# A change to a kernel

A Trainium2 kernel in Tile for eight cores. Each change is traced through the code before it is run; then its result is given, and at the end why.

## The inputs

From the reference program:

~~~python
kernel_name = 'mk_flamingo_gated_d1_seqx_r4_c5076e'
~~~

The reference program's inputs, by name, type and shape, before any split over the cores:

~~~text
x: bfloat16 [64, 128, 256]
ctx_1024: bfloat16 [64, 128, 256]
mask_Bx1x1xS2_ff0: bfloat16 [64, 1, 1, 128]
g_xattn: bfloat16 [1]
g_ffn: bfloat16 [1]
L0_xattn_Wq: bfloat16 [256, 256]
L0_xattn_bq: bfloat16 [256]
L0_xattn_Wkv: bfloat16 [256, 512]
L0_xattn_bkv: bfloat16 [512]
L0_xattn_Wp: bfloat16 [256, 256]
L0_xattn_bp: bfloat16 [256]
L0_ffn_Wg: bfloat16 [256, 8]
L0_ffn_bg: bfloat16 [8]
L0_ffn_W1: bfloat16 [8, 256, 512]
L0_ffn_b1: bfloat16 [8, 512]
L0_ffn_W2: bfloat16 [8, 512, 256]
L0_ffn_b2: bfloat16 [8, 256]
~~~

## The kernel

This version passes the check below.

~~~python
import numpy as np
import concourse.bass as bass
import concourse.tile as tile
from concourse import mybir
BF = mybir.dt.bfloat16
F32 = mybir.dt.float32
U32 = mybir.dt.uint32
I32 = mybir.dt.int32
ACT = mybir.ActivationFunctionType
ALU = mybir.AluOpType
AX = mybir.AxisListType
SHARD = ("core_a", "core_b", "hbm")
B, S, D, H, NE, HID = 8, 128, 256, 16, 8, 512
NG, GB = 2, 4
CAP = GB * S
NX = 7
ROWS = NE * CAP + 128
RW = D + 2
def input_shard_spec():
    return {
        "x": (SHARD, None, None),
        "ctx_1024": (SHARD, None, None),
        "mask_Bx1x1xS2_ff0": (SHARD, None, None, None),
    }
def kernel(tc, ins, outs):
    nc = tc.nc
    x, ctx = ins["x"], ins["ctx_1024"]
    mask = ins["mask_Bx1x1xS2_ff0"]
    out = outs[0]
    wq, wkv, wp = ins["L0_xattn_Wq"], ins["L0_xattn_Wkv"], ins["L0_xattn_Wp"]
    bq, bkv, bp = ins["L0_xattn_bq"], ins["L0_xattn_bkv"], ins["L0_xattn_bp"]
    wg, bg = ins["L0_ffn_Wg"], ins["L0_ffn_bg"]
    w1, b1, w2, b2 = ins["L0_ffn_W1"], ins["L0_ffn_b1"], ins["L0_ffn_W2"], ins["L0_ffn_b2"]
    eye = nc.inline_tensor(np.eye(128, dtype=np.float32), name="c_eye")
    p = np.arange(128)
    sel_np = np.zeros((128, 4, 128), np.float32)
    for i in range(4):
        sel_np[p % 32 == i, i, :] = 1.0
    tri_np = (p[:, None] < p[None, :]).astype(np.float32)
    sel_c = nc.inline_tensor(np.concatenate([sel_np.reshape(128, 512), tri_np], 1), name="c_sel")
    e_ = np.arange(NE)
    i_ = np.arange(NX)
    kc_np = np.concatenate([
        CAP * e_, e_, (np.ones((NE, 1)) * (S * (1 + np.arange(3)))[None, :]).ravel(),
        (e_[None, :] <= e_[:, None]).astype(np.float32).ravel(),
        (i_[:, None] * np.ones((1, NE))).ravel(), S + S * i_]).astype(np.float32)
    NK = kc_np.size
    kc_c = nc.inline_tensor(np.tile(kc_np[None, :], (128, 1)), name="c_k")
    xg = [nc.dram_tensor("xg%d" % g, [ROWS, RW], BF) for g in range(NG)]
    yg = [nc.dram_tensor("yg%d" % g, [2 * GB * S, D], BF) for g in range(NG)]
    import contextlib
    with contextlib.ExitStack() as st:
        cp = st.enter_context(tc.tile_pool(name="const", bufs=1))
        wk = st.enter_context(tc.tile_pool(name="work", bufs=3))
        sm = st.enter_context(tc.tile_pool(name="small", bufs=6))
        fk_ = st.enter_context(tc.tile_pool(name="ffn", bufs=3))
        ps = st.enter_context(tc.tile_pool(name="ps", bufs=2, space=bass.MemoryType.PSUM))
        def misc(shape, dt):
            return ps.tile(shape, dt, tag="mi", name="mi", bufs=3)
        xs = cp.tile([128, B, D], BF, name="xs")
        cs = cp.tile([128, B, D], BF, name="cs")
        wq_s = cp.tile([128, 2, D], BF, name="wq_s")
        wkv_s = cp.tile([128, 2, 2 * D], BF, name="wkv_s")
        wp_s = cp.tile([128, 2, D], BF, name="wp_s")
        def load_x(lo, hi):
            nc.sync.dma_start(xs[:, lo:hi], x[lo:hi].rearrange("b s d -> s b d"))
            nc.scalar.dma_start(cs[:, lo:hi], ctx[lo:hi].rearrange("b s d -> s b d"))
        load_x(0, 2)
        nc.sync.dma_start(wq_s[:], wq[:, :].rearrange("(t p) n -> p t n", p=128))
        nc.scalar.dma_start(wkv_s[:], wkv[:, :].rearrange("(t p) n -> p t n", p=128))
        load_x(2, 4)
        nc.sync.dma_start(wp_s[:], wp[:, :].rearrange("(t p) n -> p t n", p=128))
        load_x(4, 8)
        ident = cp.tile([128, 128], BF, name="ident")
        nc.gpsimd.dma_start(ident[:], eye[:, :])
        gx = cp.tile([128, 2], BF, name="gx")
        nc.gpsimd.dma_start(gx[:, 0:1], ins["g_xattn"][:].unsqueeze(0).to_broadcast([128, 1]))
        nc.gpsimd.dma_start(gx[:, 1:2], ins["g_ffn"][:].unsqueeze(0).to_broadcast([128, 1]))
        brow = cp.tile([1, 2, D], BF, name="brow")
        nc.gpsimd.dma_start(brow[:, 0], bq[:].unsqueeze(0))
        nc.gpsimd.dma_start(brow[:, 1], bkv[0:D].unsqueeze(0))
        orow = cp.tile([128, B, S], BF, name="orow")
        nc.gpsimd.memset(orow[:], 1.0)
        nc.gpsimd.dma_start(orow[1:2], mask.rearrange("b o q k -> (o q) b k"))
        brp = cp.tile([128, 2, 4, 4, 32], BF, name="brp")
        nc.gpsimd.memset(brp[:], 0.0)
        nc.gpsimd.memset(brp[0:2, 1, :, :, 16:17], 4.0)
        nc.gpsimd.memset(brp[0:1, 0, :, :, 16:17], 1.0)
        nc.gpsimd.memset(brp[0:1, 1, :, :, 16:17], 0.0)
        selt = cp.tile([128, 5, 128], BF, name="selt")
        nc.gpsimd.dma_start(selt[:], sel_c[:, :].rearrange("p (h k) -> p h k", h=5))
        selk, tri = selt[:, 0:4], selt[:, 4]
        bvc = cp.tile([128, 2], BF, name="bvc")
        bp_r = cp.tile([1, D], BF, name="bp_r")
        wg_s = cp.tile([128, 2, NE], BF, name="wg_s")
        bg_r = cp.tile([1, NE], BF, name="bg_r")
        b2b = cp.tile([128, NE, D], BF, name="b2b")
        kc = cp.tile([128, NK], F32, name="kc")
        iota_s, iota_8 = kc[:, 0:8], kc[:, 8:16]
        thr = kc[0:1, 16:40].rearrange("p (e m) -> p e m", e=NE)
        tri8 = kc[0:1, 40:104].rearrange("p (e f) -> p e f", e=NE)
        iota_i = kc[0:1, 104:160].rearrange("p (i e) -> p i e", i=NX)
        base_i = kc[0:1, 160:167]
        b1_c = cp.tile([128, NE, 4], BF, name="b1_c")
        w1_s = cp.tile([128, NE, 2, HID], BF, name="w1_s")
        w2_s = cp.tile([128, NE, 4, D], BF, name="w2_s")
        wu = cp.tile([128, 512], BF, name="wu")
        nc.vector.memset(wu[:], 0.0)
        ones = cp.tile([128, 128], BF, name="ones")
        nc.vector.memset(ones[:], 1.0)
        bpt = cp.tile([128, D], BF, name="bpt")
        nc.vector.memset(bpt[:], 0.0)
        tgd = cp.tile([1, 1], F32, name="tgd")
        nc.scalar.activation(tgd[:], ones[0:1, 0:1], ACT.Tanh)
        mhalf = cp.tile([128, 2], F32, name="mhalf")
        nc.gpsimd.memset(mhalf[:], -0.5)
        wqp = cp.tile([128, 2, 4, 4, 32], BF, name="wqp")
        wkp = cp.tile([128, 2, 4, 4, 32], BF, name="wkp")
        nc.vector.memset(wkp[:], 0.0)
        nc.vector.memset(wqp[:], 0.0)
        mneg = cp.tile([128, 3, 128], BF, name="mneg")
        nc.vector.memset(mneg[:], 0.0)
        for t in range(2):
            nc.gpsimd.tensor_copy(brp[0:1, t, :, :, 0:16],
                                  brow[:, t].rearrange("p (r i d) -> p i r d", r=4, i=4))
        def pad_weights(w, src):
            for t in range(2):
                nc.vector.tensor_copy(w[:, t, :, :, 0:16],
                                      src(t).rearrange("p (r i d) -> p i r d", r=4, i=4))
        tg = cp.tile([128, 2], F32, name="tg")
        nc.scalar.activation(tg[:], gx[:], ACT.Tanh)
        wv_s = cp.tile([128, 2, D], BF, name="wv_s")
        x2a = cp.tile([128, B, D], F32, name="x2a")
        zf = cp.tile([128, 11, RW], BF, name="zf")
        nc.vector.memset(zf[:], 0.0)
        nc.vector.memset(zf[:, :, D:RW].bitcast(I32), 1 << 20)
        xr = cp.tile([128, B, 2, RW], BF, name="xr")
        c02 = cp.tile([128, GB, 8], F32, name="c02")
        m8a = cp.tile([128, B, 8], F32, name="m8a")
        i8a = cp.tile([128, B, 8], U32, name="i8a")
        ga = cp.tile([128, B, 2], F32, name="ga")
        yb = cp.tile([128, B, D], BF, name="yb")
        msum = [cp.tile([128, NE], BF, name="msum%d" % b) for b in range(B)]
        lga = cp.tile([128, B, NE], F32, name="lga")
        va = [cp.tile([128, H, 17], BF, name="va%d" % k) for k in range(5)]
        for k in range(5):
            nc.gpsimd.memset(va[k][:, :, 16:17], 1.0)
        NB = {}
        def warm(n):
            wps = misc([128, 512], F32)
            for _ in range(n):
                nc.tensor.matmul(wps[:], wu[:, 0:128], wu[:], start=True, stop=True)
        def ln1(g):
            st6 = sm.tile([128, 2, 6], F32, tag="l1st", name="st6")
            mv = sm.tile([128, 2, 2], F32, tag="l1mv", name="mv")
            rs = sm.tile([128, 2], F32, tag="l1rs", name="rs")
            xn = wk.tile([128, 2, D], BF, tag="xn", name="xn")
            for k in range(2):
                nc.vector.bn_stats(st6[:, k], xs[:, 2 * g + k])
            for k in range(2):
                nc.vector.bn_aggr(mv[:, k], st6[:, k])
            nc.gpsimd.tensor_scalar_add(rs[:], mv[:, :, 1], 1e-5)
            nc.gpsimd.tensor_tensor(rs[:], rs[:], mhalf[:, 0:2], ALU.pow)
            NB["mv", g], NB["rs", g], NB["xn", g] = mv, rs, xn
        def ln1b(g):
            mv, rs, xn = NB["mv", g], NB["rs", g], NB["xn", g]
            for k in range(2):
                nc.vector.tensor_scalar(xn[:, k], xs[:, 2 * g + k], mv[:, k, 0:1], rs[:, k:k + 1],
                                        ALU.subtract, ALU.mult)
        def alloc(g):
            for nm in ("xT", "cT"):
                NB[nm, g] = wk.tile([128, 2, 2, 128], BF, tag=nm, name=nm)
            for nm in ("QT", "KT"):
                NB[nm, g] = wk.tile([128, 4, 256], BF, tag=nm, name=nm)
        def tr(g, which):
            tp = misc([128, 2, 2, 128], BF)
            for k in range(2):
                src = cs[:, 2 * g + k] if which == "cT" else NB["xn", g][:, k]
                for t in range(2):
                    nc.tensor.transpose(tp[:, t, k], src[:, t * 128:(t + 1) * 128], ident[:])
            if g == 0:
                nc.vector.tensor_copy(NB[which, g][:], tp[:])
            else:
                nc.scalar.copy(NB[which, g][:], tp[:])
        def proj(g, ii, which):
            p_ = ps.tile([128, 2, 256], F32, tag="big", name="p_", bufs=3)
            w, src, c = (wkp, "cT", 1) if which == "KT" else (wqp, "xT", 0)
            for i in range(2):
                for t in range(2):
                    nc.tensor.matmul(p_[:, i], w[:, t, 2 * ii + i], NB[src, g][:, t], start=(t == 0), stop=False)
                nc.tensor.matmul(p_[:, i], brp[:, c, 2 * ii + i], orow[:, 2 * g:2 * g + 2], start=False, stop=True)
            nc.scalar.copy(NB[which, g][:, 2 * ii:2 * ii + 2], p_[:])
        def vlog(b, b3):
            vl = misc([128, D + NE], F32)
            if b < 8:
                g, k = b // 2, b % 2
                for t in range(2):
                    nc.tensor.matmul(vl[:, 0:D], NB["cT", g][:, t, k], wv_s[:, t], start=(t == 0), stop=(t == 1))
            if b3 >= 0:
                lg = vl[:, D:D + NE]
                for t in range(2):
                    nc.tensor.matmul(lg, NB["x2T", b3][:, t], wg_s[:, t], start=(t == 0), stop=False)
                nc.tensor.matmul(lg, ones[0:1, 0:128], bg_r[:], start=False, stop=True)
                nc.vector.tensor_copy(lga[:, b3], lg)
            if b < 8:
                nc.scalar.copy(va[b % 5][:, :, 0:16], vl[:, 0:D].rearrange("p (h d) -> p h d", h=H))
        def qk(b):
            g, k = b // 2, b % 2
            return NB["QT", g], NB["KT", g], slice(k * 128, (k + 1) * 128)
        def s1_mm(b, rp):
            QT, KT, sl = qk(b)
            s1 = [ps.tile([128, 4, 128], F32, tag="s1", name="s1") for _ in range(2)]
            for i in range(4):
                for rr in range(2):
                    r = rp * 2 + rr
                    pr = slice(32 * r, 32 * r + 32)
                    nc.tensor.matmul(s1[rr][:, i], QT[pr, i, sl], KT[pr, i, sl],
                                     start=True, stop=True, tile_position=(32 * r, 0))
            NB["s1", b, rp] = s1
        def mx(b, rp, rr):
            r = rp * 2 + rr
            NB['mx'] = nc.vector.tensor_reduce(mneg[:, b % 3, 32 * r:32 * r + 4], NB["s1", b, rp][rr][:], AX.X, ALU.max, negate=True)
        def mtr(b):
            mtp = misc([128, 128], BF)
            nc.tensor.transpose(mtp[:], mneg[:, b % 3], ident[:])
            mt = wk.tile([128, 128], BF, tag="mt", name="mt")
            nc.vector.tensor_copy(mt[:], mtp[:])
            NB["mt", b] = mt
            NB["pt", b] = wk.tile([128, 4, 4, 128], BF, tag="pt", name="pt")
        def s2_mm(b, rp):
            QT, KT, sl = qk(b)
            mt = NB["mt", b]
            s2 = [ps.tile([128, 4, 128], F32, tag="big", name="s2", bufs=3) for _ in range(2)]
            for i in range(4):
                for rr in range(2):
                    r = rp * 2 + rr
                    pr = slice(32 * r, 32 * r + 32)
                    nc.tensor.matmul(s2[rr][:, i], KT[pr, i, sl], QT[pr, i, sl],
                                     start=True, stop=False, tile_position=(32 * r, 0))
                for rr in range(2):
                    r = rp * 2 + rr
                    pr = slice(32 * r, 32 * r + 32)
                    nc.tensor.matmul(s2[rr][:, i], selk[pr, i], mt[pr, :],
                                     start=False, stop=True, tile_position=(32 * r, 0))
            for rr in range(2):
                r = rp * 2 + rr
                nc.scalar.activation(NB["pt", b][:, r], s2[rr][:], ACT.Exp, scale=0.25)
        def av(b):
            pt, vb = NB["pt", b], va[b % 5]
            o = misc([128, H, 17], F32)
            for h in range(H):
                nc.tensor.matmul(o[:, h], pt[:, h // 4, h % 4], vb[:, h], start=True, stop=True)
            rec = sm.tile([128, H, 1], F32, tag="rec", name="rec")
            nc.vector.reciprocal(rec[:], o[:, :, 16:17])
            a = wk.tile([128, H, 16], BF, tag="a", name="a")
            nc.vector.tensor_tensor(a[:], o[:, :, 0:16], rec[:].to_broadcast([128, H, 16]), ALU.mult)
            NB["a", b] = a
        def atr(b):
            af = NB["a", b][:].rearrange("p h d -> p (h d)")
            atp = misc([128, 2, 128], BF)
            for t in range(2):
                nc.tensor.transpose(atp[:, t], af[:, t * 128:(t + 1) * 128], ident[:])
            at = wk.tile([128, 2, 128], BF, tag="at", name="at")
            nc.scalar.copy(at[:], atp[:])
            NB["at", b] = at
        def pjx(b):
            at = NB["at", b]
            pj = misc([128, D], F32)
            nc.tensor.matmul(pj[:], ones[:, 0:128], bpt[:], start=True, stop=False)
            for t in range(2):
                nc.tensor.matmul(pj[:], at[:, t], wp_s[:, t], start=False, stop=(t == 1))
            nc.vector.tensor_tensor(x2a[:, b], pj[:], xs[:, b], ALU.add)
            st6 = sm.tile([128, 6], F32, tag="l2st", name="st6")
            mv = sm.tile([128, 2], F32, tag="l2mv", name="mv")
            rs = sm.tile([128, 1], F32, tag="l2rs", name="rs")
            nc.vector.bn_stats(st6[:], x2a[:, b])
            nc.vector.bn_aggr(mv[:], st6[:])
            nc.gpsimd.tensor_scalar_add(rs[:], mv[:, 1:2], 1e-5)
            nc.gpsimd.tensor_tensor(rs[:], rs[:], mhalf[:, 0:1], ALU.pow)
            nmr = sm.tile([128, 1], F32, tag="l2nm", name="nmr")
            nc.gpsimd.tensor_scalar(nmr[:], mv[:, 0:1], rs[:], -1.0, ALU.mult, ALU.mult)
            NB["l2", b] = rs, nmr
        def ln2b(b):
            rs, nmr = NB["l2", b]
            nc.scalar.activation(xr[:, b, 0, 0:D], x2a[:, b], ACT.Identity, bias=nmr[:], scale=rs[:])
            nc.gpsimd.tensor_copy(xr[:, b, 1, 0:D], xr[:, b, 0, 0:D])
        def x2tr(b):
            tp = misc([128, 2, 128], BF)
            for t in range(2):
                nc.tensor.transpose(tp[:, t], xr[:, b, 0, t * 128:(t + 1) * 128], ident[:])
            x2T = wk.tile([128, 2, 128], BF, tag="x2T", name="x2T")
            nc.scalar.copy(x2T[:], tp[:])
            NB["x2T", b] = x2T
        def route(b):
            G, first = b // GB, b % GB == 0
            nc.vector.max_with_indices(m8a[:, b], i8a[:, b], lga[:, b])
            if2 = sm.tile([128, 2], F32, tag="if2", name="if2")
            nc.gpsimd.tensor_copy(if2[:], i8a[:, b, 0:2])
            mk = sm.tile([128, 2, NE], BF, tag="mk", name="mk")
            nc.vector.tensor_tensor(mk[:], iota_8.unsqueeze(1).to_broadcast([128, 2, NE]),
                                    if2[:].unsqueeze(2).to_broadcast([128, 2, NE]), ALU.is_equal)
            nc.gpsimd.tensor_tensor(msum[b][:], mk[:, 0], mk[:, 1], ALU.add)
            pp = misc([128, NE], F32)
            nc.tensor.matmul(pp[:], tri, msum[b][:], start=True, stop=first)
            for q in range(G * GB, b):
                nc.tensor.matmul(pp[:], ones[:], msum[q][:], start=False, stop=(q == b - 1))
            qs = sm.tile([128, NE], F32, tag="qs", name="qs")
            nc.vector.tensor_tensor(qs[:], pp[:], iota_s, ALU.add)
            mq = sm.tile([128, 2, NE], F32, tag="mq", name="mq")
            nc.vector.tensor_tensor(mq[:], mk[:], qs[:].unsqueeze(1).to_broadcast([128, 2, NE]), ALU.mult)
            pos = sm.tile([128, 2], F32, tag="pos", name="pos")
            nc.vector.tensor_reduce(pos[:], mq[:], AX.X, ALU.add)
            posi = sm.tile([128, 2], U32, tag="posi", name="posi")
            nc.vector.tensor_copy(posi[:], pos[:])
            for k in range(2):
                i = nc.gpsimd.indirect_dma_start(
                    out=xg[G][:, :], out_offset=bass.IndirectOffsetOnAxis(ap=posi[:, k:k + 1], axis=0),
                    in_=xr[:, b, k], in_offset=None, bounds_check=ROWS - 1, oob_is_err=False)
                ii = i.ins if hasattr(i, "ins") else i
                for q in NB.setdefault(("sc", G), []):
                    tc.declare_no_dep(ii, q.name, reason="every row has a place of its own")
                NB["sc", G].append(ii)
        def plan(G):
            tot = misc([128, NE], F32)
            for q in range(GB):
                nc.tensor.matmul(tot[:], ones[:], msum[G * GB + q][:], start=(q == 0), stop=(q == GB - 1))
            nt = sm.tile([1, NE], F32, tag="pl_n", name="nt")
            nc.vector.tensor_copy(nt[:], tot[0:1])
            cm = sm.tile([1, NE, 3], F32, tag="pl_c", name="cm")
            nc.vector.tensor_tensor(cm[:], nt[:].unsqueeze(2).to_broadcast([1, NE, 3]), thr, ALU.is_gt)
            xe = sm.tile([1, NE], F32, tag="pl_x", name="xe")
            nc.vector.tensor_reduce(xe[:], cm[:], AX.X, ALU.add)
            ce = sm.tile([1, NE, NE], F32, tag="pl_ce", name="ce")
            nc.vector.tensor_tensor(ce[:], xe[:].unsqueeze(1).to_broadcast([1, NE, NE]), tri8, ALU.mult)
            cu = sm.tile([1, NE], F32, tag="pl_cu", name="cu")
            nc.vector.tensor_reduce(cu[:], ce[:], AX.X, ALU.add)
            ge = sm.tile([1, NX, NE], F32, tag="pl_ge", name="ge")
            nc.vector.tensor_tensor(ge[:], iota_i, cu[:].unsqueeze(1).to_broadcast([1, NX, NE]), ALU.is_ge)
            ei = sm.tile([1, NX], F32, tag="pl_ei", name="ei")
            nc.vector.tensor_reduce(ei[:], ge[:], AX.X, ALU.add)
            nc.vector.tensor_tensor(ge[:], ge[:], xe[:].unsqueeze(1).to_broadcast([1, NX, NE]), ALU.mult)
            st_ = sm.tile([1, NX], F32, tag="pl_st", name="st_")
            nc.vector.tensor_reduce(st_[:], ge[:], AX.X, ALU.add)
            rw = sm.tile([1, NX], F32, tag="pl_rw", name="rw")
            nc.vector.scalar_tensor_tensor(rw[:], ei[:], float(CAP), base_i, ALU.mult, ALU.add)
            nc.vector.scalar_tensor_tensor(rw[:], st_[:], -float(S), rw[:], ALU.mult, ALU.add)
            pi = sm.tile([1, 2, NX], I32, tag="pl_pi", name="pi")
            nc.vector.tensor_scalar_min(pi[:, 0], rw[:], float(NE * CAP))
            nc.vector.tensor_scalar_min(pi[:, 1], ei[:], float(NE - 1))
            NB["plan", G] = pi
        def gates(G):
            gb = slice(G * GB, (G + 1) * GB)
            d8 = sm.tile([128, GB, 8], F32, tag="d8", name="d8")
            nc.gpsimd.tensor_tensor(d8[:], m8a[:, gb], m8a[:, gb, 0:1].to_broadcast([128, GB, 8]), ALU.subtract)
            nc.gpsimd.tensor_tensor(d8[:], c02[:], d8[:], ALU.pow)
            z = sm.tile([128, GB], F32, tag="z", name="z")
            nc.vector.tensor_reduce(z[:], d8[:], AX.X, ALU.add)
            dn = sm.tile([128, GB], F32, tag="dn", name="dn")
            nc.vector.tensor_reduce(dn[:], d8[:, :, 0:2], AX.X, ALU.add)
            nc.vector.scalar_tensor_tensor(dn[:], z[:], 1e-9, dn[:], ALU.mult, ALU.add)
            nc.vector.reciprocal(dn[:], dn[:])
            nc.vector.tensor_scalar_mul(dn[:], dn[:], tg[:, 1:2])
            nc.vector.tensor_tensor(ga[:, gb], d8[:, :, 0:2], dn[:].unsqueeze(2).to_broadcast([128, GB, 2]), ALU.mult)
        def ffn_load(G, n):
            t = {}
            t["xt"] = fk_.tile([128, RW], BF, tag="xt", name="xt", bufs=6)
            if n < NE:
                nc.sync.dma_start(t["xt"][:], xg[G][n * CAP:n * CAP + 128, :])
                t["w1"], t["w2"], t["b2"] = w1_s[:, n], w2_s[:, n], b2b[:, n]
            else:
                pi = NB["plan", G]
                i = n - NE
                rv = nc.sync.value_load(pi[0:1, 0, i:i + 1], min_val=0, max_val=NE * CAP)
                ev = nc.sync.value_load(pi[0:1, 1, i:i + 1], min_val=0, max_val=NE - 1)
                nc.sync.dma_start(t["xt"][:], xg[G][bass.ds(rv, 128), :])
                w1d = fk_.tile([128, 2, HID], BF, tag="w1d", name="w1d", bufs=3)
                w2d = fk_.tile([128, 4, D], BF, tag="w2d", name="w2d", bufs=3)
                b1d = fk_.tile([1, HID], BF, tag="b1d", name="b1d", bufs=3)
                b2d = fk_.tile([128, D], BF, tag="b2d", name="b2d", bufs=3)
                nc.sync.dma_start(w1d[:], w1[bass.ds(ev, 1)].rearrange("e (t p) n -> p (e t) n", p=128))
                nc.sync.dma_start(b1d[:], b1[bass.ds(ev, 1), :])
                nc.sync.dma_start(w2d[:], w2[bass.ds(ev, 1)].rearrange("e (t p) n -> p (e t) n", p=128))
                nc.sync.dma_start(b2d[:], b2[bass.ds(ev, 1), :].to_broadcast([128, D]))
                t["w1"], t["w2"], t["b2"], t["b1"] = w1d, w2d, b2d[:], b1d
            NB["f", G, n] = t
        def ffn_t(G, n):
            t = NB["f", G, n]
            tp = misc([128, 2, 128], BF)
            for c in range(2):
                nc.tensor.transpose(tp[:, c], t["xt"][:, c * 128:(c + 1) * 128], ident[:])
            t["xT"] = fk_.tile([128, 2, 128], BF, tag="fxT", name="fxT", bufs=3)
            nc.vector.tensor_copy(t["xT"][:], tp[:])
        def ffn_1(G, n):
            t = NB["f", G, n]
            h = ps.tile([128, 4, 128], F32, tag="big", name="h", bufs=3)
            for m in range(4):
                dyn = n >= NE
                if dyn:
                    nc.tensor.matmul(h[:, m], t["b1"][0:1, m * 128:(m + 1) * 128], ones[0:1, :], start=True, stop=False)
                for c in range(2):
                    nc.tensor.matmul(h[:, m], t["w1"][:, c, m * 128:(m + 1) * 128], t["xT"][:, c],
                                     start=(c == 0 and not dyn), stop=(c == 1))
            t["hT"] = fk_.tile([128, 4, 128], BF, tag="fhT", name="fhT", bufs=3)
            if dyn:
                nc.scalar.activation(t["hT"][:], h[:], ACT.Gelu)
            else:
                for m in range(4):
                    nc.scalar.activation(t["hT"][:, m], h[:, m], ACT.Gelu, bias=b1f[:, n, m:m + 1])
        def ffn_2(G, n):
            t = NB["f", G, n]
            y = ps.tile([128, D], F32, tag="s1", name="y")
            for m in range(4):
                nc.tensor.matmul(y[:], t["hT"][:, m], t["w2"][:, m], start=(m == 0), stop=(m == 3))
            yt = fk_.tile([128, D], BF, tag="fyt", name="fyt", bufs=4)
            nc.vector.tensor_tensor(yt[:], y[:], t["b2"], ALU.add)
            i = nc.gpsimd.indirect_dma_start(
                out=yg[G][:, :], out_offset=bass.IndirectOffsetOnAxis(ap=t["xt"][:, D:RW].bitcast(U32), axis=0),
                in_=yt[:], in_offset=None, bounds_check=2 * GB * S - 1, oob_is_err=False)
            ii = i.ins if hasattr(i, "ins") else i
            for q in NB.setdefault(("sy", G), []):
                tc.declare_no_dep(ii, q.name, reason="every result has a place of its own")
            NB["sy", G].append(ii)
        def bulk(gate):
            ds = []
            for G in range(NG):
                for c in range(3):
                    ds.append(nc.sync.dma_start(xg[G][c * 1408:(c + 1) * 1408, :].rearrange("(p a) d -> p a d", p=128), zf[:]))
                if G == 0:
                    for e in range(NE):
                        for dst, src in ((w1_s, w1), (w2_s, w2)):
                            ds.append(nc.sync.dma_start(dst[:, e], src[e].rearrange("(t p) n -> p t n", p=128)))
                    ds.append(nc.sync.dma_start(b2b[:], b2[:, :].unsqueeze(0).to_broadcast([128, NE, D])))
            for d in ds:
                tc.add_manual_dep(d.ins if hasattr(d, "ins") else d, gate.name,
                                  mybir.DependencyInfo(mybir.DependencyClass.Sync, mybir.DependencyReason.DATA),
                                  reason="behind the first loads")
        NT = NE + NX
        def ffn_steps(G):
            for k in range(NT + 2):
                if k < NT:
                    ffn_t(G, k)
                if 0 <= k - 1 < NT:
                    ffn_1(G, k - 1)
                if 0 <= k - 2 < NT:
                    ffn_2(G, k - 2)
                yield
        def combine(b):
            G, l = b // GB, b % GB
            yl = fk_.tile([128, 2, D], BF, tag="yl", name="yl", bufs=4)
            nc.sync.dma_start(yl[:], yg[G][l * 2 * S:(l + 1) * 2 * S, :].rearrange("(p k) d -> p k d", k=2))
            ac = fk_.tile([128, D], F32, tag="ac", name="ac", bufs=2)
            nc.vector.scalar_tensor_tensor(ac[:], yl[:, 0], ga[:, b, 0:1], x2a[:, b], ALU.mult, ALU.add)
            nc.vector.scalar_tensor_tensor(yb[:, b], yl[:, 1], ga[:, b, 1:2], ac[:], ALU.mult, ALU.add)
        ET = mybir.EngineType
        with tc.manual_schedule(engines={ET.PE, ET.Activation, ET.DVE, ET.Pool}):
            alloc(0)
            alloc(1)
            pad_weights(wkp, lambda t: wkv_s[:, t, 0:D])
            warm(9)
            ln1(0)
            tr(0, "cT")
            warm(4)
            pad_weights(wqp, lambda t: wq_s[:, t])
            ln1b(0)
            nc.gpsimd.tensor_scalar_mul(wv_s[:], wkv_s[:, :, D:2 * D], tg[:, 0:1])
            for ii in range(2):
                proj(0, ii, "KT")
            warm(3)
            tr(0, "xT")
            warm(3)
            for ii in range(2):
                proj(0, ii, "QT")
            warm(3)
            vlog(0, -1)
            tr(1, "cT")
            ln1(1)
            nc.gpsimd.dma_start(bvc[:], bkv[D:2 * D].rearrange("(t p) -> p t", p=128))
            nc.gpsimd.dma_start(bp_r[:], bp[:].unsqueeze(0))
            nc.gpsimd.dma_start(wg_s[:], wg[:, :].rearrange("(t p) n -> p t n", p=128))
            nc.gpsimd.dma_start(bg_r[:], bg[:].unsqueeze(0))
            nc.gpsimd.iota(xr[:, :, :, D:RW].bitcast(I32).rearrange("p b k o -> p b (k o)"),
                           pattern=[[2 * S, B], [1, 2]], base=0, channel_multiplier=2)
            for G in range(1, NG):
                nc.gpsimd.tensor_scalar_add(
                    xr[:, G * GB:(G + 1) * GB, :, D:RW].bitcast(I32), xr[:, G * GB:(G + 1) * GB, :, D:RW].bitcast(I32),
                    -2 * S * GB * G)
            nc.gpsimd.memset(c02[:], float(np.exp(0.2)))
            nc.gpsimd.dma_start(kc[:], kc_c[:, :])
            nc.gpsimd.dma_start(b1_c[:], b1[:, :].rearrange("e (m p) -> p e m", p=128))
            b1f = cp.tile([128, NE, 4], F32, name="b1f")
            nc.gpsimd.tensor_copy(b1f[:], b1_c[:])
            for j in range(12):
                g = j // 2 + 1
                fk = g < 4 and j % 2 == 0
                fq = g < 4 and j % 2 == 1
                q1, q2, q3, q4 = (0 <= j - d < 8 for d in (1, 2, 3, 4))
                if j < 8:
                    s1_mm(j, 0)
                    mx(j, 0, 0)
                    if j == 0:
                        bulk(NB["mx"].ins if hasattr(NB["mx"], "ins") else NB["mx"])
                if q1:
                    mtr(j - 1)
                if q3:
                    ln2b(j - 3)
                if q2:
                    av(j - 2)
                if fq:
                    proj(g, 0, "QT")
                if j < 2:
                    warm(4 - 2 * j)
                if j < 8:
                    mx(j, 0, 1)
                if q1:
                    s2_mm(j - 1, 0)
                if fk:
                    proj(g, 0, "KT")
                    ln1b(g)
                if fq:
                    proj(g, 1, "QT")
                if j < 8:
                    s1_mm(j, 1)
                    mx(j, 1, 0)
                if q2:
                    atr(j - 2)
                if q1:
                    s2_mm(j - 1, 1)
                if j < 8:
                    mx(j, 1, 1)
                if j < 7 or q4:
                    vlog(j + 1, j - 4 if q4 else -1)
                if j < 2:
                    warm(4 - 2 * j)
                if fk:
                    proj(g, 1, "KT")
                    tr(g, "xT")
                if j % 2 == 1 and g + 1 < 4:
                    alloc(g + 1)
                    tr(g + 1, "cT")
                    ln1(g + 1)
                if j == 1:
                    bps = misc([1, D], F32)
                    for t in range(2):
                        nc.tensor.matmul(bps[:], bvc[:, t:t + 1], wp_s[:, t], start=(t == 0), stop=False)
                    nc.tensor.matmul(bps[:], ones[0:1, 0:1], bp_r[:], start=False, stop=True)
                    nc.vector.tensor_scalar_mul(bpt[0:1], bps[:], tg[0:1, 0:1])
                if q2:
                    pjx(j - 2)
                if q3:
                    x2tr(j - 3)
                if q4:
                    route(j - 4)
                if j == 7:
                    plan(0)
                    gates(0)
                if j >= 8:
                    for _ in range(3):
                        next(steps)
                if j == 7:
                    for n in range(NT):
                        ffn_load(0, n)
                    steps = ffn_steps(0)
            plan(1)
            gates(1)
            for n in range(NT):
                ffn_load(1, n)
            for _ in steps:
                pass
            for b in range(GB):
                combine(b)
            for _ in ffn_steps(1):
                pass
            for b in range(GB, B):
                combine(b)
        every = cp.tile([128, 8, B * D], BF, name="every")
        with tc.collective(replica_groups=[list(range(8))], shared_outs=[every[:]], sems=1) as cc:
            (recv,) = cc.sems
            cc.remote_dma_broadcast_einops(every[:], yb[:].rearrange("p b d -> p (b d)"),
                                           remote_sem=recv, repeat="R p f -> S p R f")
            cc.wait_inc(recv, 16, acquire=[every[:]])
        nc.sync.dma_start(out[:, :, :].rearrange("(r b) s d -> s r b d", r=8),
                          every[:].rearrange("p r (b d) -> p r b d", b=B))
~~~

## The check

Each version is built for the chip and then run in the instruction-level simulator with its race detector on. The run must end, and the outputs must be finite and agree with the reference within bounds. A version can fail by a data race, a semaphore race, a deadlock, NaN or inf, wrong values, a read of memory that it has not written, or a refusal by the build. The simulator fills memory that was never written with NaN and refuses most reads of bytes that still belong to an earlier tile. Tile gives a tile its slot at its first write; tiles of one tag take their slots in the order in which the code first writes them, while other ready work may be reordered; a deadlock over slots is found when the kernel is built. The race detector takes semaphore waits and drains, with what follows from them, as order. Queue order serves between TensorE's matmuls and transposes, except in the row-tile case below; on another engine it does not order a compute instruction's write after an earlier compute instruction's read, whatever the distance. It also counts as data races, when nothing orders them, two engines on one PSUM bank and 32-partition quadrant, reads included; two matmuls from different row tiles of one tiling mode into one bank and quadrant; and two Pool instructions in which different Q7 cores both read or both write the same 16 partitions, the cores being counted from each operand's start partition. A wait on an engine's compute instruction covers its earlier compute instructions. Most reads of SBUF or PSUM bytes last written under another tensor's name are refused, padding included.

## Change 1, to the kernel above

~~~diff
--- before.py
+++ after.py
@@ -94,7 +94,6 @@
         bp_r = cp.tile([1, D], BF, name="bp_r")
         wg_s = cp.tile([128, 2, NE], BF, name="wg_s")
         bg_r = cp.tile([1, NE], BF, name="bg_r")
-        b2b = cp.tile([128, NE, D], BF, name="b2b")
         kc = cp.tile([128, NK], F32, name="kc")
         iota_s, iota_8 = kc[:, 0:8], kc[:, 8:16]
         thr = kc[0:1, 16:40].rearrange("p (e m) -> p e m", e=NE)
@@ -102,8 +101,12 @@
         iota_i = kc[0:1, 104:160].rearrange("p (i e) -> p i e", i=NX)
         base_i = kc[0:1, 160:167]
         b1_c = cp.tile([128, NE, 4], BF, name="b1_c")
-        w1_s = cp.tile([128, NE, 2, HID], BF, name="w1_s")
-        w2_s = cp.tile([128, NE, 4, D], BF, name="w2_s")
+        W2O, B2O, B1O, WW = 2 * HID, 2 * HID + 4 * D, 2 * HID + 5 * D, 2 * HID + 5 * D + 8
+        wall = cp.tile([128, NE, WW], BF, name="wall")
+        def expert(w):
+            return {"w1": w[:, 0:W2O].rearrange("p (t n) -> p t n", t=2),
+                    "w2": w[:, W2O:B2O].rearrange("p (t n) -> p t n", t=4),
+                    "b2": w[:, B2O:B1O], "b1": w[:, B1O:WW].bitcast(F32)}
         wu = cp.tile([128, 512], BF, name="wu")
         nc.vector.memset(wu[:], 0.0)
         ones = cp.tile([128, 128], BF, name="ones")
@@ -135,7 +138,6 @@
         nc.vector.memset(zf[:], 0.0)
         nc.vector.memset(zf[:, :, D:RW].bitcast(I32), 1 << 20)
         xr = cp.tile([128, B, 2, RW], BF, name="xr")
-        c02 = cp.tile([128, GB, 8], F32, name="c02")
         m8a = cp.tile([128, B, 8], F32, name="m8a")
         i8a = cp.tile([128, B, 8], U32, name="i8a")
         ga = cp.tile([128, B, 2], F32, name="ga")
@@ -283,6 +285,7 @@
         def ln2b(b):
             rs, nmr = NB["l2", b]
             nc.scalar.activation(xr[:, b, 0, 0:D], x2a[:, b], ACT.Identity, bias=nmr[:], scale=rs[:])
+        def ln2c(b):
             nc.gpsimd.tensor_copy(xr[:, b, 1, 0:D], xr[:, b, 0, 0:D])
         def x2tr(b):
             tp = misc([128, 2, 128], BF)
@@ -291,27 +294,28 @@
             x2T = wk.tile([128, 2, 128], BF, tag="x2T", name="x2T")
             nc.scalar.copy(x2T[:], tp[:])
             NB["x2T", b] = x2T
-        def route(b):
-            G, first = b // GB, b % GB == 0
+        def r1(b):
             nc.vector.max_with_indices(m8a[:, b], i8a[:, b], lga[:, b])
-            if2 = sm.tile([128, 2], F32, tag="if2", name="if2")
-            nc.gpsimd.tensor_copy(if2[:], i8a[:, b, 0:2])
             mk = sm.tile([128, 2, NE], BF, tag="mk", name="mk")
             nc.vector.tensor_tensor(mk[:], iota_8.unsqueeze(1).to_broadcast([128, 2, NE]),
-                                    if2[:].unsqueeze(2).to_broadcast([128, 2, NE]), ALU.is_equal)
-            nc.gpsimd.tensor_tensor(msum[b][:], mk[:, 0], mk[:, 1], ALU.add)
+                                    i8a[:, b, 0:2].unsqueeze(2).to_broadcast([128, 2, NE]), ALU.is_equal)
+            nc.vector.tensor_tensor(msum[b][:], mk[:, 0], mk[:, 1], ALU.add)
+            NB["mk", b] = mk
+        def r2(b):
+            G, first = b // GB, b % GB == 0
             pp = misc([128, NE], F32)
             nc.tensor.matmul(pp[:], tri, msum[b][:], start=True, stop=first)
             for q in range(G * GB, b):
                 nc.tensor.matmul(pp[:], ones[:], msum[q][:], start=False, stop=(q == b - 1))
             qs = sm.tile([128, NE], F32, tag="qs", name="qs")
             nc.vector.tensor_tensor(qs[:], pp[:], iota_s, ALU.add)
+            NB["qs", b] = qs
+        def r3(b):
+            G, mk, qs = b // GB, NB["mk", b], NB["qs", b]
             mq = sm.tile([128, 2, NE], F32, tag="mq", name="mq")
             nc.vector.tensor_tensor(mq[:], mk[:], qs[:].unsqueeze(1).to_broadcast([128, 2, NE]), ALU.mult)
-            pos = sm.tile([128, 2], F32, tag="pos", name="pos")
-            nc.vector.tensor_reduce(pos[:], mq[:], AX.X, ALU.add)
             posi = sm.tile([128, 2], U32, tag="posi", name="posi")
-            nc.vector.tensor_copy(posi[:], pos[:])
+            nc.vector.tensor_reduce(posi[:], mq[:], AX.X, ALU.add)
             for k in range(2):
                 i = nc.gpsimd.indirect_dma_start(
                     out=xg[G][:, :], out_offset=bass.IndirectOffsetOnAxis(ap=posi[:, k:k + 1], axis=0),
@@ -321,38 +325,51 @@
                     tc.declare_no_dep(ii, q.name, reason="every row has a place of its own")
                 NB["sc", G].append(ii)
         def plan(G):
-            tot = misc([128, NE], F32)
+            tot = ps.tile([128, NE], F32, tag="s1", name="tot")
             for q in range(GB):
                 nc.tensor.matmul(tot[:], ones[:], msum[G * GB + q][:], start=(q == 0), stop=(q == GB - 1))
             nt = sm.tile([1, NE], F32, tag="pl_n", name="nt")
             nc.vector.tensor_copy(nt[:], tot[0:1])
+            yield
             cm = sm.tile([1, NE, 3], F32, tag="pl_c", name="cm")
             nc.vector.tensor_tensor(cm[:], nt[:].unsqueeze(2).to_broadcast([1, NE, 3]), thr, ALU.is_gt)
+            yield
             xe = sm.tile([1, NE], F32, tag="pl_x", name="xe")
             nc.vector.tensor_reduce(xe[:], cm[:], AX.X, ALU.add)
+            yield
             ce = sm.tile([1, NE, NE], F32, tag="pl_ce", name="ce")
             nc.vector.tensor_tensor(ce[:], xe[:].unsqueeze(1).to_broadcast([1, NE, NE]), tri8, ALU.mult)
+            yield
             cu = sm.tile([1, NE], F32, tag="pl_cu", name="cu")
             nc.vector.tensor_reduce(cu[:], ce[:], AX.X, ALU.add)
+            yield
             ge = sm.tile([1, NX, NE], F32, tag="pl_ge", name="ge")
             nc.vector.tensor_tensor(ge[:], iota_i, cu[:].unsqueeze(1).to_broadcast([1, NX, NE]), ALU.is_ge)
+            yield
             ei = sm.tile([1, NX], F32, tag="pl_ei", name="ei")
             nc.vector.tensor_reduce(ei[:], ge[:], AX.X, ALU.add)
+            yield
             nc.vector.tensor_tensor(ge[:], ge[:], xe[:].unsqueeze(1).to_broadcast([1, NX, NE]), ALU.mult)
+            yield
             st_ = sm.tile([1, NX], F32, tag="pl_st", name="st_")
             nc.vector.tensor_reduce(st_[:], ge[:], AX.X, ALU.add)
+            yield
             rw = sm.tile([1, NX], F32, tag="pl_rw", name="rw")
             nc.vector.scalar_tensor_tensor(rw[:], ei[:], float(CAP), base_i, ALU.mult, ALU.add)
+            yield
             nc.vector.scalar_tensor_tensor(rw[:], st_[:], -float(S), rw[:], ALU.mult, ALU.add)
+            yield
             pi = sm.tile([1, 2, NX], I32, tag="pl_pi", name="pi")
+            NB["plan", G] = pi
             nc.vector.tensor_scalar_min(pi[:, 0], rw[:], float(NE * CAP))
+            yield
             nc.vector.tensor_scalar_min(pi[:, 1], ei[:], float(NE - 1))
-            NB["plan", G] = pi
+            yield
         def gates(G):
             gb = slice(G * GB, (G + 1) * GB)
             d8 = sm.tile([128, GB, 8], F32, tag="d8", name="d8")
-            nc.gpsimd.tensor_tensor(d8[:], m8a[:, gb], m8a[:, gb, 0:1].to_broadcast([128, GB, 8]), ALU.subtract)
-            nc.gpsimd.tensor_tensor(d8[:], c02[:], d8[:], ALU.pow)
+            nc.vector.tensor_tensor(d8[:], m8a[:, gb], m8a[:, gb, 0:1].to_broadcast([128, GB, 8]), ALU.subtract)
+            nc.scalar.activation(d8[:], d8[:], ACT.Exp, scale=0.2)
             z = sm.tile([128, GB], F32, tag="z", name="z")
             nc.vector.tensor_reduce(z[:], d8[:], AX.X, ALU.add)
             dn = sm.tile([128, GB], F32, tag="dn", name="dn")
@@ -366,22 +383,16 @@
             t["xt"] = fk_.tile([128, RW], BF, tag="xt", name="xt", bufs=6)
             if n < NE:
                 nc.sync.dma_start(t["xt"][:], xg[G][n * CAP:n * CAP + 128, :])
-                t["w1"], t["w2"], t["b2"] = w1_s[:, n], w2_s[:, n], b2b[:, n]
+                t.update(expert(wall[:, n]))
             else:
                 pi = NB["plan", G]
                 i = n - NE
+                ev = nc.sync.value_load(pi[0:1, 1, i:i + 1], min_val=0, max_val=NE - 1)
                 rv = nc.sync.value_load(pi[0:1, 0, i:i + 1], min_val=0, max_val=NE * CAP)
-                ev = nc.sync.value_load(pi[0:1, 1, i:i + 1], min_val=0, max_val=NE - 1)
+                wd = fk_.tile([128, WW], BF, tag="wd", name="wd", bufs=4)
+                nc.sync.dma_start(wd[:], wall[:, bass.ds(ev, 1), :].rearrange("p o w -> p (o w)"))
                 nc.sync.dma_start(t["xt"][:], xg[G][bass.ds(rv, 128), :])
-                w1d = fk_.tile([128, 2, HID], BF, tag="w1d", name="w1d", bufs=3)
-                w2d = fk_.tile([128, 4, D], BF, tag="w2d", name="w2d", bufs=3)
-                b1d = fk_.tile([1, HID], BF, tag="b1d", name="b1d", bufs=3)
-                b2d = fk_.tile([128, D], BF, tag="b2d", name="b2d", bufs=3)
-                nc.sync.dma_start(w1d[:], w1[bass.ds(ev, 1)].rearrange("e (t p) n -> p (e t) n", p=128))
-                nc.sync.dma_start(b1d[:], b1[bass.ds(ev, 1), :])
-                nc.sync.dma_start(w2d[:], w2[bass.ds(ev, 1)].rearrange("e (t p) n -> p (e t) n", p=128))
-                nc.sync.dma_start(b2d[:], b2[bass.ds(ev, 1), :].to_broadcast([128, D]))
-                t["w1"], t["w2"], t["b2"], t["b1"] = w1d, w2d, b2d[:], b1d
+                t.update(expert(wd))
             NB["f", G, n] = t
         def ffn_t(G, n):
             t = NB["f", G, n]
@@ -394,18 +405,12 @@
             t = NB["f", G, n]
             h = ps.tile([128, 4, 128], F32, tag="big", name="h", bufs=3)
             for m in range(4):
-                dyn = n >= NE
-                if dyn:
-                    nc.tensor.matmul(h[:, m], t["b1"][0:1, m * 128:(m + 1) * 128], ones[0:1, :], start=True, stop=False)
                 for c in range(2):
                     nc.tensor.matmul(h[:, m], t["w1"][:, c, m * 128:(m + 1) * 128], t["xT"][:, c],
-                                     start=(c == 0 and not dyn), stop=(c == 1))
+                                     start=(c == 0), stop=(c == 1))
             t["hT"] = fk_.tile([128, 4, 128], BF, tag="fhT", name="fhT", bufs=3)
-            if dyn:
-                nc.scalar.activation(t["hT"][:], h[:], ACT.Gelu)
-            else:
-                for m in range(4):
-                    nc.scalar.activation(t["hT"][:, m], h[:, m], ACT.Gelu, bias=b1f[:, n, m:m + 1])
+            for m in range(4):
+                nc.scalar.activation(t["hT"][:, m], h[:, m], ACT.Gelu, bias=t["b1"][:, m:m + 1])
         def ffn_2(G, n):
             t = NB["f", G, n]
             y = ps.tile([128, D], F32, tag="s1", name="y")
@@ -427,9 +432,10 @@
                     ds.append(nc.sync.dma_start(xg[G][c * 1408:(c + 1) * 1408, :].rearrange("(p a) d -> p a d", p=128), zf[:]))
                 if G == 0:
                     for e in range(NE):
-                        for dst, src in ((w1_s, w1), (w2_s, w2)):
-                            ds.append(nc.sync.dma_start(dst[:, e], src[e].rearrange("(t p) n -> p t n", p=128)))
-                    ds.append(nc.sync.dma_start(b2b[:], b2[:, :].unsqueeze(0).to_broadcast([128, NE, D])))
+                        w = expert(wall[:, e])
+                        ds.append(nc.sync.dma_start(w["w1"], w1[e].rearrange("(t p) n -> p t n", p=128)))
+                        ds.append(nc.sync.dma_start(w["w2"], w2[e].rearrange("(t p) n -> p t n", p=128)))
+                    ds.append(nc.sync.dma_start(wall[:, :, B2O:B1O], b2[:, :].unsqueeze(0).to_broadcast([128, NE, D])))
             for d in ds:
                 tc.add_manual_dep(d.ins if hasattr(d, "ins") else d, gate.name,
                                   mybir.DependencyInfo(mybir.DependencyClass.Sync, mybir.DependencyReason.DATA),
@@ -484,16 +490,22 @@
                 nc.gpsimd.tensor_scalar_add(
                     xr[:, G * GB:(G + 1) * GB, :, D:RW].bitcast(I32), xr[:, G * GB:(G + 1) * GB, :, D:RW].bitcast(I32),
                     -2 * S * GB * G)
-            nc.gpsimd.memset(c02[:], float(np.exp(0.2)))
             nc.gpsimd.dma_start(kc[:], kc_c[:, :])
             nc.gpsimd.dma_start(b1_c[:], b1[:, :].rearrange("e (m p) -> p e m", p=128))
-            b1f = cp.tile([128, NE, 4], F32, name="b1f")
-            nc.gpsimd.tensor_copy(b1f[:], b1_c[:])
-            for j in range(12):
+            nc.gpsimd.tensor_copy(wall[:, :, B1O:WW].bitcast(F32), b1_c[:])
+            def rest(gen, n=1):
+                for _ in range(n):
+                    if next(gen, None) is None:
+                        pass
+            fsteps = None
+            for j in range(13):
                 g = j // 2 + 1
                 fk = g < 4 and j % 2 == 0
                 fq = g < 4 and j % 2 == 1
-                q1, q2, q3, q4 = (0 <= j - d < 8 for d in (1, 2, 3, 4))
+                q1, q2, q3, q4, q5 = (0 <= j - d < 8 for d in (1, 2, 3, 4, 5))
+                tail = j >= 9
+                if j == 9:
+                    fsteps = ffn_steps(0)
                 if j < 8:
                     s1_mm(j, 0)
                     mx(j, 0, 0)
@@ -501,23 +513,31 @@
                         bulk(NB["mx"].ins if hasattr(NB["mx"], "ins") else NB["mx"])
                 if q1:
                     mtr(j - 1)
-                if q3:
-                    ln2b(j - 3)
                 if q2:
                     av(j - 2)
                 if fq:
                     proj(g, 0, "QT")
                 if j < 2:
                     warm(4 - 2 * j)
+                if q5:
+                    r2(j - 5)
                 if j < 8:
                     mx(j, 0, 1)
                 if q1:
                     s2_mm(j - 1, 0)
+                if q5:
+                    r3(j - 5)
+                if j == 8:
+                    pgen = plan(0)
+                    rest(pgen, 5)
                 if fk:
                     proj(g, 0, "KT")
                     ln1b(g)
                 if fq:
                     proj(g, 1, "QT")
+                if q3:
+                    ln2b(j - 3)
+                    ln2c(j - 3)
                 if j < 8:
                     s1_mm(j, 1)
                     mx(j, 1, 0)
@@ -527,17 +547,22 @@
                     s2_mm(j - 1, 1)
                 if j < 8:
                     mx(j, 1, 1)
+                if j == 8:
+                    rest(pgen, 30)
+                    gates(0)
+                    for n in range(NT):
+                        ffn_load(0, n)
                 if j < 7 or q4:
                     vlog(j + 1, j - 4 if q4 else -1)
+                if q4:
+                    r1(j - 4)
+                if tail:
+                    rest(fsteps)
                 if j < 2:
                     warm(4 - 2 * j)
                 if fk:
                     proj(g, 1, "KT")
                     tr(g, "xT")
-                if j % 2 == 1 and g + 1 < 4:
-                    alloc(g + 1)
-                    tr(g + 1, "cT")
-                    ln1(g + 1)
                 if j == 1:
                     bps = misc([1, D], F32)
                     for t in range(2):
@@ -548,28 +573,24 @@
                     pjx(j - 2)
                 if q3:
                     x2tr(j - 3)
-                if q4:
-                    route(j - 4)
-                if j == 7:
-                    plan(0)
-                    gates(0)
-                if j >= 8:
-                    for _ in range(3):
-                        next(steps)
-                if j == 7:
-                    for n in range(NT):
-                        ffn_load(0, n)
-                    steps = ffn_steps(0)
-            plan(1)
-            gates(1)
+                if j % 2 == 1 and g + 1 < 4:
+                    alloc(g + 1)
+                    tr(g + 1, "cT")
+                    ln1(g + 1)
+                if tail:
+                    rest(fsteps, 2)
+            pgen = plan(1)
+            for k in range(NT + 2):
+                rest(fsteps)
+                rest(pgen, 3)
             for n in range(NT):
                 ffn_load(1, n)
-            for _ in steps:
-                pass
-            for b in range(GB):
-                combine(b)
-            for _ in ffn_steps(1):
-                pass
+            fsteps = ffn_steps(1)
+            for k in range(NT + 2):
+                rest(fsteps)
+                if 6 <= k < 6 + GB:
+                    combine(k - 6)
+            gates(1)
             for b in range(GB, B):
                 combine(b)
         every = cp.tile([128, 8, B * D], BF, name="every")
~~~

### Trace

1. Hunks in order.
   - `b2b`, `w1_s`, `w2_s` become one tile `wall` [128, 8, WW]; `expert()` cuts views from it. `c02` goes.
   - `ln2b` splits off `ln2c`. `route` becomes `r1`, `r2`, `r3`; `if2` and `pos` go, `posi` is reduced directly, and `msum` moves to VectorE.
   - `plan` becomes a generator, with `tot` under tag `s1`. `gates` uses VectorE and ACT `Exp`.
   - `ffn_load` copies `wd` (4 bufs) out of `wall` at a register offset; `ffn_1` takes its bias from `t["b1"]`.
   - `bulk` fills `wall`; `b1f` becomes a region of `wall`.
   - The main loop runs 13 trips with calls moved; the tail interleaves `plan(1)`, `ffn_steps` and `combine`; `gates(1)` goes near the end.

2. Layout of `wall`. W2O = 1024, B2O = 1024 + 1024 = 2048, B1O = 1024 + 1280 = 2304, WW = 2312. A row is 4624 bytes, b1 starts at byte 4608, and eight bf16 are four F32. Both numbers are multiples of 4, so for every expert e the offset e·4624 + 4608 is 4-byte aligned within the tile, as the SBUF page of the Trainium skill asks of an fp32 operand. The views are w1 [128,2,512], w2 [128,4,256], b2 [128,256] and b1 [128,4].

3. Who writes `wall` before it is read? `bulk` writes `w["w1"]` and `w["w2"]` for e = 0..7 and `wall[:, :, B2O:B1O]` for all e. `nc.gpsimd.tensor_copy(wall[:, :, B1O:WW].bitcast(F32), b1_c[:])` writes the remaining 16 bytes of each row. Ranges 0–1024–2048–2304–2312 leave no gap. All are issued by j=0, the first `ffn_load` is at j=8, and the writes are under the same tile, so Tile has the read-after-write edges for both the static reads and the dynamic copy. No unwritten byte is found.

4. The `wd` DMA: `wall[:, bass.ds(ev, 1), :]` with ev in 0..7 reaches at most element 8·2312, the row's end. Partitions remain dim 0, the last dim is contiguous, and the dtype does not change, so HWDGE is legal from sync. The DMA page of the Trainium skill gives SBUF an entry in the DGE table, so a register offset there has an address base. Nothing writes `wall` later, so there is no write-after-read.

5. Slots of `wd` and `xt`. Loads n = 0..14: `xt` n=6 needs n=0 released by its scatter in `ffn_2(0)`; `wd` n=12 needs n=8 released by `ffn_2(8)`, whose `xt` and `wd` come earlier. For the last trip, n=14 needs `wd` n=10 and `xt` n=8. Every need points to a smaller n.

6. Could `combine(0)` at k=6 of `ffn_steps(1)` lock up? Its VectorE operation waits for `yl`, whose sync DMA is written after all fifteen `ffn_load(1)`. Load n=14 needs `ffn_2(8)` at step 10, behind `combine(0)` on VectorE. Strict code order on sync would close a cycle. But sync is outside `engines={ET.PE, ET.Activation, ET.DVE, ET.Pool}`; the first writes within a tag keep code order, and `yl` is another tag with free slots. A ready `yl` may go ahead of an `xt` still lacking a slot. The old placement, with `combine` before all of `ffn_steps(1)`, needed that more strongly from n=6 on. `yl` needs only the G=0 scatters, which precede it.

7. Generator counts. `ffn_steps(0)` yields 17 times: j = 9..12 takes 3 each = 12, and the following 17 trips finish it. `plan` yields 13 times: 5 + 30 at j=8, and 51 for `plan(1)`. `next(gen, None)` tolerates exhaustion. `NB["plan", G]` is set before `pi` is written, but both columns are issued before `ffn_load`.

8. Routing order. `r1(b)` is at j=b+4 after `vlog` wrote `lga[:, b]`; `r2` and `r3` are at j=b+5. For b=0: j=4, then 5. For b=3: j=7, then 8, with `r3(3)` before `plan(0)` and before `ffn_load(0)`. For b=7: j=11, then 12, within `range(13)`. `xr[:, b]` is written at j=b+3. `mk` lives one trip with 6 slots. `plan(0)` needs `msum` 0..3, ready at j=7; `plan(1)` needs 4..7, ready at j=11.

9. Operands. `is_equal` takes F32 `iota_8` and U32 `i8a`; the VectorE page says integers are converted to fp32, exact below 2^24, and these are 0..7. `tensor_reduce(posi[:], mq[:], AX.X, ALU.add)` has a U32 output. The accumulation is fp32 inside, and the sum has one nonzero term of at most 3584 + 511, whole and exact. Does a low-precision check hit? A 4-byte output is no narrow one; the printed lines do not settle what the builder tests, so some doubt stays. `msum` in bf16 holds 0 or 1.

10. `gates`: d8 = m8 − max ≤ 0, then `Exp` with scale 0.2, equal to exp(0.2)^d. ACT reads and writes F32 SBUF in place, elementwise. `ga[:, 0:4]` is written at j=8 before `combine(0)`; `gates(1)` precedes `combine(4)`. `m8a` 4..7 is complete at j=11.

11. PSUM. `mi` 3, `big` 3, `s1` 2 is eight banks, unchanged. `tot` under `s1` at j=8 follows `mx(7, 1, 1)`, and its reader `nt` comes before the first yield, so no `y` waits on a later reader. `pp` is read by `qs` in the same `r2`. Each tile's reader is issued soon after, in one program order, so the fixed engine orders cannot cross.

12. Moved `alloc`, `tr` and `ln1`: j=1 prepares g=2 and j=3 prepares g=3, before `proj` at j=2 and 4. `x2tr(j-3)` still follows `ln2b(j-3)`, and `vlog` reads `x2T` one trip later with three slots. The rows of `xr` still carry their iota.

13. Space. 36,864 bytes of weights become 36,992, dynamic tiles go from 16,896 to 18,496, and `c02`, `b1f`, `if2` and `pos` leave: less than 1.5 KiB of growth, small.

14. Bias. Dynamic experts now get the per-partition F32 b1 copied inside `wd`, in the same layout "p e m" that static ones use, so h[:, m] meets b1[m·128 + p]. Values agree.

15. Weighing: no certain fault follows. The riskiest new access is the dynamic copy of `wd` from `wall`, closed by the full coverage in step 3; the remaining doubt is the U32 reduction in step 9. The forecast is a pass.

Verdict before the run: it passes the check (chance of passing: 77 in 100).

### Result

The version was refused by the build.

~~~text
ValueError: Not accumulating in float32! This might be a precision bug. Fix or silence `with nc.allow_low_precision(reason=...):`
~~~

## Trying a fix

Step 9 of the trace asked about this line and left it open. The message "Not accumulating in float32!" fits `nc.vector.tensor_reduce(posi[:], mq[:], AX.X, ALU.add)` in `r3`, the one add reduction whose output, `posi`, is U32. The repair gives the add an F32 output, then converts.

~~~diff
--- before.py
+++ after.py
@@ -316,5 +316,7 @@
             nc.vector.tensor_tensor(mq[:], mk[:], qs[:].unsqueeze(1).to_broadcast([128, 2, NE]), ALU.mult)
             posi = sm.tile([128, 2], U32, tag="posi", name="posi")
-            nc.vector.tensor_reduce(posi[:], mq[:], AX.X, ALU.add)
+            pos = sm.tile([128, 2], F32, tag="pos", name="pos")
+            nc.vector.tensor_reduce(pos[:], mq[:], AX.X, ALU.add)
+            nc.vector.tensor_copy(posi[:], pos[:])
             for k in range(2):
                 i = nc.gpsimd.indirect_dma_start(
~~~

Every add reduction now writes F32, so the builder has no ground left for this message; `pos` and the copy are the original pair. The cost is 32 bytes per partition in each of six slots. The refusal came at the first `r3`, so later code is untested: the dynamic copy out of `wall`, the mixed U32 comparison in `r1`, and the order of `combine` against the loads of `ffn_load(1)` may hide a second fault. A pass is still likelier. Chance of passing: 66 in 100.

The patched version passed the check.

The pass bears out the cause: with the add in F32 and the conversion apart, the build accepts the program and the simulator finds no fault; it was not run on a chip. The patch cures the fault and gives up only the merged reduction, restoring one VectorE copy per block. The forecast's "so later code is untested" is wrong for the builder's check at the call of the comparison in `r1`: `r1(0)` is issued at j=4, before the first `r3` at j=5.

## Why change 1 failed

The rule comes from the message: outside `allow_low_precision`, the builder refuses an add reduction whose output tile is not float32, whatever the values. Before the change `route` kept to it, reducing into the F32 tile `pos` and converting with a separate `nc.vector.tensor_copy(posi[:], pos[:])`. The numbers were never at risk: a slot base up to 3584 plus a rank up to 511 is at most 4095, exact in fp32.

On a chip. The build refuses this version, so no program exists and nothing reaches a chip.

The trace in hindsight. Step 9 reached the right line and quoted it, then argued from arithmetic: "The accumulation is fp32 inside" and "A 4-byte output is no narrow one". It granted that the printed lines do not settle what the builder tests, yet leaned on element width, and step 15 ranked the copy of `wd` as the greater risk. Step 15's "no certain fault follows" is false: the reduction into `posi` is refused at every build. The printed code gave a sign: every add reduction of the passing kernel writes F32, and `route` spent a separate tile and a copy to reach U32.

Step 13's totals recount correctly: 32,768 + 4,096 bytes before and 8 · 4,624 = 36,992 after; dynamic tiles 3 · (2,048 + 2,048 + 1,024 + 512) = 16,896 before and 4 · 4,624 = 18,496 after.

To carry over. When a change merges an F32 add reduction with the conversion after it, check the dtype of the reduction's output tile: this builder refuses a U32 one even where the values are exact, unless `allow_low_precision` surrounds it.
